# A change to a kernel

A Trainium2 kernel in raw Bass. Each change is traced through the code before it is run; then its result is given, and at the end why.

## The inputs

From the reference program:

~~~python
kernel_name = 'mk_decoder_postln_d2_seqx_r8_daa6f8'
~~~

The reference program's inputs, by name, type and shape:

~~~text
x: float32 [64, 64, 128]
ctx_1024: float32 [64, 64, 128]
mask_BxS2_bk0: bool [64, 64]
L0_attn_Wq: float32 [128, 128]
L0_attn_bq: float32 [128]
L0_attn_Wk: float32 [128, 128]
L0_attn_bk: float32 [128]
L0_attn_Wv: float32 [128, 128]
L0_attn_bv: float32 [128]
L0_attn_Wo: float32 [128, 128]
L0_attn_bo: float32 [128]
L0_attn_rel_bias: float32 [16, 257]
L0_xattn_Wq: float32 [128, 128]
L0_xattn_Wk: float32 [128, 128]
L0_xattn_Wv: float32 [128, 128]
L0_xattn_Wo: float32 [128, 128]
L0_ffn_Ws1: float32 [128, 64]
L0_ffn_Ws2: float32 [64, 128]
L0_ffn_W1: float32 [8, 128, 64]
L0_ffn_W2: float32 [8, 64, 128]
L0_ffn_Wr: float32 [128, 8]
L1_attn_proj_mat: float32 [8, 128]
L1_attn_Wq: float32 [128, 128]
L1_attn_bq: float32 [128]
L1_attn_Wk: float32 [128, 128]
L1_attn_bk: float32 [128]
L1_attn_Wv: float32 [128, 128]
L1_attn_bv: float32 [128]
L1_attn_Wo: float32 [128, 128]
L1_attn_bo: float32 [128]
L1_xattn_g1: float32 [128]
L1_xattn_b1: float32 [128]
L1_xattn_g2: float32 [128]
L1_xattn_b2: float32 [128]
L1_xattn_Wq: float32 [128, 1024]
L1_xattn_Wkv: float32 [128, 2048]
L1_xattn_Wout: float32 [1024, 128]
L1_ffn_norm1_w: float32 [128]
L1_ffn_w1: float32 [512, 128]
L1_ffn_act_scale: float32 [1]
L1_ffn_act_bias: float32 [1]
L1_ffn_norm2_w: float32 [512]
L1_ffn_w2: float32 [128, 512]
~~~

## The kernel

This version passes the check below. Parts that the changes do not touch are left out, as marked.

~~~python
from contextlib import ExitStack
import numpy as np
import concourse.bass as bass
from concourse import mybir
F32 = mybir.dt.float32
BF16 = mybir.dt.bfloat16
I32 = mybir.dt.int32
ALU = mybir.AluOpType
ACT = mybir.ActivationFunctionType
AX = mybir.AxisListType
P = 128
S = 64
B = 64
H = 16
DH = 8
NT = B * S // P
T = 4
# ... lines 18 to 22 left out
CONST = {"ident": P, "headmask": H, "cos": S, "sin": S}
# ... lines 24 to 37 left out
class Count:
    def __init__(self, i, per):
        self.i, self.per = i, per
    def __call__(self, n):
        assert 1 <= n <= self.per
        return self.i * self.per + n
# ... lines 44 to 53 left out
def residual_step(nc, c, norm, step, tile, t, branch, x):
    step(nc.vector.tensor_tensor(norm.sums[:, t, :], branch, x, ALU.add))
# ... lines 56 to 58 left out
def residual_group(nc, c, norm, step, i, branch, x):
    step(nc.vector.tensor_tensor(norm.sums[:, :, :], branch, x, ALU.add))
    for t in range(T):
        last = nc.vector.bn_stats(norm.stats[:, t, :], norm.sums[:, t, :])
# ... lines 63 to 65 left out
        last = nc.vector.bn_aggr(norm.moments[:, t, :], norm.stats[:, t, :])
# ... lines 67 to 70 left out
def attention_phase(nc, ctx, c, name, cross):
    sb = lambda n, shape, dt=F32: ctx.enter_context(nc.sbuf_tensor(f"{name}_{n}", shape, dt))
# ... lines 73 to 75 left out
    stream, moments, rstd, ps = c["stream"], c["moments"], c["rstd"], c["psum"]
    pre = "c_" if cross else "a_"
    scale = float(DH) ** -0.5
# ... lines 79 to 95 left out
    names = ("staged xT_ps xT_sb proj_ps proj_sb v_ps v_sb kx scores softening shifted exped pT_ps pT_sb pv_ps inverse "
# ... lines 97 to 99 left out
    with nc.Block() as block:
# ... lines 101 to 108 left out
        def _(pe):
            def columns_of(g):
                pe.wait_ge(s["staged"], Count(g, 1)(1))
                for t in range(T):
                    last = nc.tensor.transpose(ps[:, 0, t * P:(t + 1) * P], xs[:, t, :], k("ident"))
                last.then_inc(s["xT_ps"], 1)
# ... lines 115 to 119 left out
            def project_in(g):
                pe.wait_ge(s["xT_sb"], Count(g, 1)(1))
# ... lines 122 to 129 left out
            def values(g):
# ... lines 131 to 136 left out
                last.then_inc(s["v_ps"], 1)
            def scores(g, t):
# ... lines 139 to 142 left out
                elif t == 1:
                    pe.wait_ge(s["v_sb"], Count(g, 1)(1))
# ... lines 145 to 208 left out
        def _(act):
            def columns_of(g):
                act.wait_ge(s["xT_ps"], Count(g, 1)(1))
                nc.scalar.copy(xT[:, :], ps[:, 0, :]).then_inc(s["xT_sb"], 1)
# ... lines 213 to 215 left out
            def project_in(g):
                if not cross:
                    act.wait_ge(s["proj_ps"], Count(g, 1)(1))
                    nc.scalar.activation(KT[:, :], ps[:, 0, :], ACT.Identity, bias=w("a_bk")).then_inc(s["proj_sb"], 1)
                    nc.scalar.activation(QT[:, :], ps[:, 1, :], ACT.Identity, bias=c["bq_scaled"][:, :],
                                         scale=scale).then_inc(s["proj_sb"], 1)
            def exponent(g, t):
                act.wait_ge(s["shifted"], Count(g, T)(t + 1))
                nc.scalar.activation(prob[:, t % 2, :, :], prob[:, t % 2, :, :], ACT.Exp,
                                     scale=scale if cross else 1.0).then_inc(s["exped"], 1)
# ... lines 226 to 253 left out
        def _(dve):
            def stage(g):
                for t in range(T):
                    tile = g * T + t
                    last = nc.vector.tensor_scalar(xs[:, t, :], stream[:, bass.ds(tile, 1), :],
                                                   moments[:, bass.ds(tile, 1), 0], rstd[:, bass.ds(tile, 1)],
                                                   ALU.subtract, ALU.mult)
                last.then_inc(s["staged"], 1)
                dve.wait_ge(s["staged"], Count(g, 1)(1))
                if cross:
                    nc.vector.tensor_scalar(stream[:, bass.ds(g * T, T), :], xs[:, :, :], 1.0, None, ALU.mult)
                else:
                    nc.vector.tensor_tensor(stream[:, bass.ds(g * T, T), :], xs[:, :, :],
                                            w("a_bo").unsqueeze(1).to_broadcast([P, T, P]), ALU.add)
            def rope(g):
                dve.wait_ge(s["proj_ps"], Count(g, 1)(1))
                for n, tab in enumerate(("cos", "sin", "cos", "sin")):
# ... lines 271 to 274 left out
            def values(g):
                dve.wait_ge(s["v_ps"], Count(g, 1)(1))
                for q in range(2):
                    for par in range(2):
# ... lines 279 to 282 left out
                        else:
                            bv = w("a_bv")[par * S:(par + 1) * S, :].rearrange("p (j e d) -> p j e d", e=2, d=DH)[:, :, par, :]
                            last = nc.vector.tensor_tensor(dst, src, bv.unsqueeze(1).to_broadcast([S, 4, PAIRS, DH]), ALU.add)
                last.then_inc(s["v_sb"], 1)
            def soften(g, t):
# ... lines 288 to 292 left out
                if not cross:
                    step(nc.vector.tensor_tensor(prob[:, t % 2, :, :], sc, c["relbias"][:, :, :], ALU.add))
                    sc = prob[:, t % 2, :, :]
                step(nc.vector.tensor_reduce(top[:, t % 2, :], sc, AX.X, ALU.max))
                nc.vector.tensor_tensor(prob[:, t % 2, :, :], sc, top[:, t % 2, :].unsqueeze(2).to_broadcast([P, H, S]),
                                        ALU.subtract).then_inc(s["shifted"], 1)
# ... lines 299 to 339 left out
        def _(pool):
            def keys(g, t):
                if t == 0:
                    if cross:
                        pool.wait_ge(s["roped"], Count(g, 1)(1))
                        nc.gpsimd.tensor_tensor(KT[:, :], ropes[:, 2, :], ropes[:, 3, :], ALU.add).then_inc(s["proj_sb"], 1)
                        nc.gpsimd.tensor_tensor(QT[:, :], ropes[:, 0, :], ropes[:, 1, :], ALU.add).then_inc(s["proj_sb"], 1)
# ... lines 347 to 364 left out
def stage_tiles(nc, c, xs, i):
    for t in range(T):
        tile = i * T + t
        last = nc.vector.tensor_scalar(xs[:, t, :], c["stream"][:, bass.ds(tile, 1), :], c["moments"][:, bass.ds(tile, 1), 0],
                                       c["rstd"][:, bass.ds(tile, 1)], ALU.subtract, ALU.mult)
    return last
def experts_phase(nc, ctx, c, name):
    sb = lambda n, shape, dt=F32: ctx.enter_context(nc.sbuf_tensor(f"{name}_{n}", shape, dt))
    s = {n: c["sem"](f"{name}_{n}") for n in (
        "staged xT_ps xT_sb logits_ps pad_zero gap expgap prob up pick relu_done gated hidden down_ps down_sb y_ps "
        "steps tile_done turn_done").split()}
    w, ps = c["w"], c["psum"]
# ... lines 377 to 384 left out
    with nc.Block() as block:
        @block.tensor
        def _(pe):
            pe.wait_ge(s["pad_zero"], 1)
            with pe.Fori(0, G) as i:
                one, up, down = Count(i, 1), Count(i, C + 1), Count(i, C)
                pe.wait_ge(s["staged"], one(1))
                for t in range(T):
                    last = nc.tensor.transpose(ps[:, 0, t * P:(t + 1) * P], xs[:, t, :], c["const"]("ident"))
                last.then_inc(s["xT_ps"], 1)
                pe.wait_ge(s["xT_sb"], one(1))
# ... lines 396 to 414 left out
                raise_(1)
                pick(0)
                pick(1)
                for n in range(C + 1):
                    if n + 2 < C + 1:
                        raise_(n + 2)
                    if n + 2 < C:
                        pick(n + 2)
                    pe.wait_ge(s["hidden"], up(n + 1))
                    last = nc.tensor.matmul(ps[:, 6, :], w("e_w2")[:, n * P:(n + 1) * P], hid[:, n, :],
                                            start=(n == 0), stop=(n == C))
                last.then_inc(s["down_ps"], 1)
                pe.wait_ge(s["down_sb"], one(1))
                for t in range(T):
                    last = nc.tensor.transpose(ps[:, 7, t * P:(t + 1) * P], yT[:, t * P:(t + 1) * P], c["const"]("ident"))
                last.then_inc(s["y_ps"], 1)
                pe.wait_ge(s["turn_done"], one(1))
        @block.scalar
        def _(act):
            with act.Fori(0, G) as i:
                one, up, down = Count(i, 1), Count(i, C + 1), Count(i, C)
                act.wait_ge(s["xT_ps"], one(1))
                nc.scalar.copy(xT[:, :], ps[:, 0, :]).then_inc(s["xT_sb"], 1)
                act.wait_ge(s["gap"], one(1))
                nc.scalar.activation(gap[:, :], gap[:, :], ACT.Exp).then_inc(s["expgap"], 1)
                def relu_of(n):
                    rows = P if n < C else F
                    act.wait_ge(s["up"], up(n + 1))
                    if 2 <= n < C:
                        act.wait_ge(s["gated"], down(n - 1))
                    nc.scalar.activation(relu[0:rows, n % 2, :], ps[0:rows, 2 + n % 2, :], ACT.Relu).then_inc(s["relu_done"], 1)
                relu_of(0)
                for n in range(C + 1):
                    if n + 1 <= C:
                        if n + 1 == C:
                            act.wait_ge(s["gated"], down(C - 1))
                        relu_of(n + 1)
                    if n < C:
                        act.wait_ge(s["gated"], down(n + 1))
                        nc.scalar.activation(hid[:, n, :], gated[:, n % 2, :], ACT.Square).then_inc(s["hidden"], 1)
                    else:
                        act.wait_ge(s["relu_done"], up(C + 1))
                        nc.scalar.activation(hid[0:F, n, :], relu[0:F, n % 2, :], ACT.Square).then_inc(s["hidden"], 1)
                act.wait_ge(s["down_ps"], one(1))
                nc.scalar.copy(yT[:, :], ps[:, 6, :]).then_inc(s["down_sb"], 1)
                act.wait_ge(s["turn_done"], one(1))
        @block.vector
        def _(dve):
            nc.vector.memset(hid[:, C, :], 0.0).then_inc(s["pad_zero"], 1)
            with dve.Fori(0, G) as i:
                one, up, down = Count(i, 1), Count(i, C + 1), Count(i, C)
                step = Chain(dve, s["steps"], i, STEPS)
                stage_tiles(nc, c, xs, i).then_inc(s["staged"], 1)
                dve.wait_ge(s["logits_ps"], one(1))
                nc.vector.tensor_scalar(logits[:, :, :], ps[:, 1, 0:T * E].rearrange("p (t e) -> p t e", e=E), 1.0, None, ALU.mult)
                for t in range(T):
                    last = nc.vector.max(best[:, t, :], ps[:, 1, t * E:(t + 1) * E])
                step(last)
                nc.vector.tensor_tensor(gap[:, :], best[:, :, 1], best[:, :, 0], ALU.subtract).then_inc(s["gap"], 1)
                step(nc.vector.tensor_tensor(chosen[:, :, :], logits[:, :, :], best[:, :, 0:1].to_broadcast([P, T, E]), ALU.is_equal))
                dve.wait_ge(s["expgap"], one(1))
                step(nc.vector.tensor_scalar(gap[:, :], gap[:, :], 1.0, None, ALU.add))
                step(nc.vector.reciprocal(gap[:, :], gap[:, :]))
                step(nc.vector.tensor_scalar(gap[:, :], gap[:, :], 1.0, None, ALU.is_ge))
                nc.vector.tensor_tensor(prob[:, :, :, :], chosen[:, :, :].unsqueeze(3).to_broadcast([P, T, E, F]),
                                        gap[:, :].unsqueeze(2).unsqueeze(3).to_broadcast([P, T, E, F]), ALU.mult).then_inc(s["prob"], 1)
                for n in range(C):
                    dve.wait_ge(s["relu_done"], up(n + 1))
                    dve.wait_ge(s["pick"], down(n + 1))
                    if n >= 2:
                        dve.wait_ge(s["hidden"], up(n - 1))
                    nc.vector.tensor_tensor(gated[:, n % 2, :], ps[:, 4 + n % 2, :], relu[:, n % 2, :], ALU.mult).then_inc(s["gated"], 1)
                for t in range(T):
                    if t == 0:
                        dve.wait_ge(s["y_ps"], one(1))
                    residual_step(nc, c, norm, step, i * T + t, t, ps[:, 7, t * P:(t + 1) * P], xs[:, t, :]).then_inc(s["tile_done"], 1)
                dve.wait_ge(s["tile_done"], Count(i, T)(T))
                assert step.n == STEPS, step.n
                keep_moments(nc, c, norm, i).then_inc(s["turn_done"], 1)
                dve.wait_ge(s["turn_done"], one(1))
# ... lines 495 to 501 stand in the diff
    Q4 = H // 4
    UNIT = 1024
    KU = H * M // UNIT
    UPG = T * KU + Q4 * 2
    MAGIC = 1.5 * 2.0 ** 23
    TWO_PI, HALF_PI = 6.2831850, 1.5707962
    xs, xT, norm = sb("xs", [P, T, P]), sb("xT", [P, T * P]), Norm(sb)
# ... lines 509 to 514 stand in the diff
    kvs = sb("kvs", [P, Q4, 2, M])
    kvm = sb("kvm", [P, T, Q4, 2, P])
    oT, yT = sb("oT", [P, Q4, T * P]), sb("yT", [P, T * P])
    half_pi, qb, vb = sb("half_pi", [P, 1]), sb("qb", [P, 1]), sb("vb", [P, P])
    kb = sb("kb", [P, 1])
    turn_scale = float(DH) ** -0.5 / (2 * np.pi)
    with nc.Block() as block:
        @block.tensor
        def _(pe):
            def columns_of(g):
                pe.wait_ge(s["staged"], Count(g, 1)(1))
                for t in range(T):
                    last = nc.tensor.transpose(ps[:, 6, t * P:(t + 1) * P], xs[:, t, :], c["const"]("ident"))
                last.then_inc(s["xT_ps"], 1)
            def keys_and_values(g):
                pe.wait_ge(s["xT_sb"], Count(g, 1)(1))
                nc.tensor.matmul(ps[:, 7, :], w("f_wk"), xT[:, :], start=True, stop=True).then_inc(s["k_ps"], 1)
                for t in range(T):
                    last = nc.tensor.matmul(ps[:, 6, t * P:(t + 1) * P], xT[:, t * P:(t + 1) * P], w("f_wv"), start=True, stop=True)
                last.then_inc(s["v_ps"], 1)
            def queries(g):
                pe.wait_ge(s["k_sb"], Count(g, 1)(1))
                nc.tensor.matmul(ps[:, 7, :], w("f_wq"), xT[:, :], start=True, stop=True).then_inc(s["q_ps"], 1)
            def angles(g, n):
                unit = Count(g, UPG)
                if n == 0:
                    pe.wait_ge(s["k_sb"], Count(g, 1)(1))
                if n == T * KU:
                    pe.wait_ge(s["q_sb"], Count(g, 1)(1))
                if n >= 2:
                    pe.wait_ge(s["reduced"], unit(n - 1))
                for q in range(2):
                    out = ps[:, 2 * (n % 2) + q, :]
                    if n < T * KU:
                        t, u = divmod(n, KU)
                        h = u * 8 + q * 4
                        last = nc.tensor.matmul(out, kT[:, t * P:(t + 1) * P], projX[:, h:h + 4, :], start=True, stop=True)
# ... lines 552 to 569 stand in the diff
                    pe.wait_ge(s["kvT_sb"], Count(g, T)(t))
                for q in range(Q4):
                    for e in range(2):
                        n = 2 * q + e
                        last = nc.tensor.transpose(ps[:, 6 + n // 4, (n % 4) * P:(n % 4 + 1) * P], kvs[:, q, e, :], c["const"]("ident"))
                last.then_inc(s["kvT_ps"], 1)
            def outputs(g, q):
                pe.wait_ge(s["feats"], Count(g, UPG)(T * KU + 2 * q + 2))
                if q == 0:
                    pe.wait_ge(s["kvT_sb"], Count(g, T)(T))
                if q >= 2:
                    pe.wait_ge(s["o_sb"], Count(g, Q4)(q - 1))
                for t in range(T):
                    for e in range(2):
                        for r in range(4):
                            last = nc.tensor.matmul(ps[32 * r:32 * r + 32, 4 + q % 2, t * P:(t + 1) * P],
                                                    kvm[:, t, q, e, 32 * r:32 * r + 32], qf[:, q % 2, r, e, t * P:(t + 1) * P],
                                                    start=(e == 0), stop=(e == 1))
                last.then_inc(s["o_ps"], 1)
            def combine(g):
                for par in range(2):
                    for q in range(Q4):
                        if par == 0:
                            pe.wait_ge(s["o_sb"], Count(g, Q4)(q + 1))
                        at = (par * Q4 + q) * P
                        toks = oT[:, q, :].rearrange("p (t b s) -> p t b s", b=2, s=S)[:, :, par, :]
                        last = nc.tensor.matmul(ps[:, 6, par * 256:(par + 1) * 256], w("f_wo")[:, at:at + P], toks,
                                                start=(q == 0), stop=(q == Q4 - 1))
                last.then_inc(s["y_ps"], 1)
                pe.wait_ge(s["yT_sb"], Count(g, 1)(1))
                for t in range(T):
                    last = nc.tensor.transpose(ps[:, 7, t * P:(t + 1) * P], yT[:, t * P:(t + 1) * P], c["const"]("ident"))
                last.then_inc(s["yt_ps"], 1)
# ... lines 603 to 610 stand in the diff
                for q in range(Q4):
                    for n in (T * KU + 2 * q + 2, T * KU + 2 * q + 3):
                        if n < UPG:
                            angles(g, n)
                        elif ahead:
                            pe.wait_ge(s["reduced"], Count(g, UPG)(n - 1))
                            angles(g + 1, n - UPG)
                    if ahead and q == 0:
                        pe.wait_ge(s["kvT_sb"], Count(g, T)(T))
                        columns_of(g + 1)
                    if ahead and q == 1:
                        keys_and_values(g + 1)
                    if ahead and q == 2:
                        queries(g + 1)
                    outputs(g, q)
                if ahead:
                    pe.wait_ge(s["v_sb"], Count(g + 1, 1)(1))
                    pe.wait_ge(s["q_sb"], Count(g + 1, 1)(1))
                combine(g)
                if ahead:
                    pe.wait_ge(s["out_read"], Count(g, 1)(1))
            pe.wait_ge(s["consts"], 6)
            columns_of(0)
            keys_and_values(0)
            queries(0)
            angles(0, 0)
            angles(0, 1)
            with pe.Fori(0, G - 1) as g:
                main(g, True)
            main(G - 1, False)
        @block.scalar
        def _(act):
            nc.scalar.mul(qb[:, :], w("f_bq"), turn_scale).then_inc(s["consts"], 1)
            nc.scalar.mul(kb[:, :], w("f_bk"), turn_scale).then_inc(s["consts"], 1)
            nc.scalar.mul(vb[:, :], w("f_bv"), 1.0 / M).then_inc(s["consts"], 1)
            act.wait_ge(s["consts"], 6)
# ... lines 647 to 652 stand in the diff
                if n < T * KU:
                    if n >= 2 and n % KU == 0:
                        act.wait_ge(s["kv_ps"], Count(g, T)(n // KU))
                    sin, cos = feats[:, n % 2, :, 1, :], feats[:, n % 2, :, 0, :]
                    view = lambda a: a.rearrange("p (h m) -> p h m", m=M)
                else:
                    v = n - T * KU
                    if v >= 4 and v % 2 == 0:
                        act.wait_ge(s["o_ps"], Count(g, Q4)(v // 2 - 1))
# ... lines 662 to 668 stand in the diff
                act.wait_ge(s["kv_ps"], Count(g, T)(t + 1))
                if t >= 1:
                    act.wait_ge(s["kvT_ps"], Count(g, T)(t))
# ... lines 672 to 677 stand in the diff
                    if ahead and n == T * KU + 1:
                        columns_of(g + 1)
                act.wait_ge(s["y_ps"], Count(g, 1)(1))
                nc.scalar.copy(yT[:, :].rearrange("p (t b s) -> p b t s", b=2, s=S),
                               ps[:, 6, :].rearrange("p (b t s) -> p b t s", b=2, s=S)).then_inc(s["yT_sb"], 1)
            columns_of(0)
            with act.Fori(0, G - 1) as g:
                main(g, True)
            main(G - 1, False)
        @block.vector
        def _(dve):
            nc.vector.memset(half_pi[:, :], HALF_PI).then_inc(s["consts"], 1)
            nc.vector.memset(vS[:, :, :, :], 0.0).then_inc(s["consts"], 1)
            dve.wait_ge(s["consts"], 6)
            def stage(g):
                stage_tiles(nc, c, xs, g).then_inc(s["staged"], 1)
                dve.wait_ge(s["staged"], Count(g, 1)(1))
                nc.vector.tensor_tensor(c["stream"][:, bass.ds(g * T, T), :], xs[:, :, :],
                                        w("f_bo").unsqueeze(1).to_broadcast([P, T, P]), ALU.add)
            def keys(g):
                dve.wait_ge(s["k_ps"], Count(g, 1)(1))
                nc.vector.tensor_scalar(kT[:, :], ps[:, 7, :], turn_scale, kb[:, :], ALU.mult, ALU.add).then_inc(s["k_sb"], 1)
            def values(g):
                dve.wait_ge(s["v_ps"], Count(g, 1)(1))
                for b in range(2):
                    half = slice(b * S, (b + 1) * S)
                    last = nc.vector.scalar_tensor_tensor(
                        vS[half, :, :, b * DH:(b + 1) * DH], ps[half, 6, :].rearrange("p (t h d) -> p t h d", h=H, d=DH), 1.0 / M,
                        vb[half, :].rearrange("p (h d) -> p h d", d=DH).unsqueeze(1).to_broadcast([S, T, H, DH]), ALU.mult, ALU.add)
                last.then_inc(s["v_sb"], 1)
            def queries(g):
# ... lines 709 to 721 stand in the diff
            def keep_kv(g, t):
                dve.wait_ge(s["kvT_ps"], Count(g, T)(t + 1))
                nc.vector.tensor_copy(kvm[:, t, :, :, :], ps[:, 6:8, :].rearrange("p a (b e m) -> p (a b) e m", b=2, e=2)).then_inc(s["kvT_sb"], 1)
            def keep_o(g, q):
                dve.wait_ge(s["o_ps"], Count(g, Q4)(q + 1))
                nc.vector.tensor_copy(oT[:, q, :], ps[:, 4 + q % 2, :]).then_inc(s["o_sb"], 1)
            def main(g, ahead):
                for n in range(2, UPG + (2 if ahead else 0)):
                    if n < UPG:
                        reduce_(g, n, Count(g, UPG)(n + 1))
                    else:
                        dve.wait_ge(s["feats"], Count(g, UPG)(n - 1))
                        reduce_(g + 1, n - UPG, Count(g + 1, UPG)(n - UPG + 1))
                    if n < T * KU and n % 2 == 1 and n >= 5:
                        keep_kv(g, (n - 5) // 2)
                    v = n - T * KU
                    if v == 0:
                        keep_kv(g, T - 2)
                        if ahead:
                            stage(g + 1)
                    if v == 2:
                        keep_kv(g, T - 1)
                    if ahead and v == 5:
                        keys(g + 1)
                        values(g + 1)
                    if v >= 4 and v % 2 == 0 and v < 8:
                        keep_o(g, v // 2 - 2)
                    if ahead and v == 7:
                        queries(g + 1)
                keep_o(g, Q4 - 2)
                keep_o(g, Q4 - 1)
                dve.wait_ge(s["yt_ps"], Count(g, 1)(1))
                residual_group(nc, c, norm, Chain(dve, s["steps"], g, 3), g, ps[:, 7, :].rearrange("p (t d) -> p t d", d=P),
                               c["stream"][:, bass.ds(g * T, T), :]).then_inc(s["out_read"], 1)
            stage(0)
            keys(0)
            values(0)
            queries(0)
            reduce_(0, 0, 1)
            reduce_(0, 1, 2)
            with dve.Fori(0, G - 1) as g:
                main(g, True)
            main(G - 1, False)
        @block.gpsimd
        def _(pool):
            nc.gpsimd.tensor_tensor(projX[:, :, :], w("f_proj").unsqueeze(1).to_broadcast([P, H, M]),
                                    c["const"]("headmask").unsqueeze(2).to_broadcast([P, H, M]), ALU.mult).then_inc(s["consts"], 1)
def latents_phase(nc, ctx, c, name):
    sb = lambda n, shape, dt=F32: ctx.enter_context(nc.sbuf_tensor(f"{name}_{n}", shape, dt))
    s = {n: c["sem"](f"{name}_{n}") for n in (
        "mats_in ab_ps ab_sb stats2 root2 ctx_in prep prep_steps consts staged scaled latT_ps latT_sb ctxT_ps XT_sb X_ps X_sb "
        "th_ps th_sb th16 rough top diag scores exped sums share px_ps px_sb recip y_ps yT_sb yt_ps steps out_read prep0 prep1 prep2 taken XT16").split()}
    w, ps = c["w"], c["psum"]
    norm = Norm(sb)
    lat, cx = sb("lat", [P, T, P]), sb("cx", [P, T, P])
    momc = sb("momc", [P, NT, 2])
    rstd2, rstdc = sb("rstd2", [P, NT]), sb("rstdc", [P, NT])
    keep, drop, bias = sb("keep", [P, NT]), sb("drop", [P, NT]), sb("bias", [P, B])
    A, N = sb("A", [P, H, P]), sb("N", [P, H, P])
    ident, ident16 = c["const"]("ident"), c["ident16"]
    ones16, ones32 = sb("ones16", [P, P], BF16), sb("ones32", [P, P])
    with ExitStack() as early:
        load = lambda n, shape, dt=F32: early.enter_context(nc.sbuf_tensor(f"{name}_{n}", shape, dt))
        mats = load("mats", [P, 4, PAIRS, P])
        cs = load("cs", [P, NT, P])
        mask = load("mask", [P, NT + B], mybir.dt.uint8)
        stats, momt = load("stats2", [P, T, 6]), load("momt", [P, T, 2])
        with nc.Block() as block:
            @block.sync
            def _(sp):
                sp.dma_start(mats[:, :, :, :], c["l_mats"]).then_inc(s["mats_in"], 16)
                sp.dma_start(mask[:, :], c["mask"]).then_inc(s["mats_in"], 16)
                sp.dma_start(cs[:, :, :], c["ctx"]).then_inc(s["ctx_in"], 16)
            @block.tensor
            def _(pe):
                pe.wait_ge(s["mats_in"], 32)
                for h in range(H):
                    if h == 8:
                        pe.wait_ge(s["ab_sb"], 4)
                    par = h % 2
# ... lines 802 to 808 left out
            def _(act):
                for q in range(2):
                    act.wait_ge(s["ab_ps"], q + 1)
                    for par in range(2):
                        heads = slice(8 * q + par, 8 * q + 8, 2)
                        nc.scalar.activation(A[:, heads, :], ps[:, par, :].rearrange("p (h d) -> p h d", d=P), ACT.Copy,
                                             scale=0.125).then_inc(s["ab_sb"], 1)
# ... lines 816 to 820 left out
            def _(dve):
# ... lines 822 to 825 left out
                nc.vector.tensor_scalar(drop[:, :], mask[:, 0:NT], -1.0, 1.0, ALU.mult, ALU.add)
                nc.vector.tensor_scalar(bias[:, :], mask[:, NT:NT + B], 1e30, 1e30, ALU.mult, ALU.subtract)
# ... lines 828 to 831 left out
                nc.vector.tensor_scalar(rstd2[:, :], rstd2[:, :], LN_EPS, None, ALU.add)
# ... lines 833 to 844 left out
                nc.vector.tensor_scalar(rstdc[:, :], momc[:, :, 1], LN_EPS, None, ALU.add).then_inc(s["stats2"], 1)
# ... lines 846 to 865 left out
    with nc.Block() as block:
# ... lines 867 to 873 left out
        def _(pe):
            def heads(g, gathered):
                one, head = Count(g, 1), Count(g, H)
                pe.wait_ge(s["staged"], one(1))
# ... lines 878 to 970 left out
        def _(act):
# ... lines 972 to 982 left out
            def main(g):
                batch = Count(g, GB)
                for b in range(GB):
# ... lines 986 to 988 left out
                    nc.scalar.activation(prob[:, b % 4, :, :], ps[:, 2:4, :], ACT.Exp,
                                         bias=bias_now[:, b:b + 1]).then_inc(s["exped"], 1)
# ... lines 991 to 1001 left out
        def _(dve):
            def prepare(g, after):
# ... lines 1004 to 1006 left out
                for t in range(T):
                    tile = g * T + t
                    nc.vector.tensor_scalar(lat[:, t, :], c["stream"][:, bass.ds(tile, 1), :], c["moments"][:, bass.ds(tile, 1), 0],
                                            rstd2[:, bass.ds(tile, 1)], ALU.subtract, ALU.mult)
                    nc.vector.tensor_scalar(xs[:, t, :], c["stream"][:, bass.ds(tile, 1), :], c["moments"][:, bass.ds(tile, 1), 0],
                                            c["rstd"][:, bass.ds(tile, 1)], ALU.subtract, ALU.mult)
                for t in range(T):
                    tile = g * T + t
                    last = nc.vector.tensor_scalar(cx[:, t, :], craw[:, t, :], momc[:, bass.ds(tile, 1), 0],
                                                   rstdc[:, bass.ds(tile, 1)], ALU.subtract, ALU.mult)
# ... lines 1017 to 1064 left out
            nc.vector.tensor_scalar(bias_now[:, :], bias[:, 0:GB], 1.0, None, ALU.mult)
            heads(0, None)
            start(0)
            with dve.Fori(0, G - 1) as g:
                main(g, True)
                dve.wait_ge(s["exped"], Count(g, GB)(GB))
                nc.vector.tensor_scalar(bias_now[:, :], bias[:, bass.ds((g + 1) * GB, GB)], 1.0, None, ALU.mult)
# ... lines 1072 to 1079 left out
        def _(pool):
            wide = lambda a: a.unsqueeze(1).to_broadcast([P, T, P])
            group = lambda a, g: a[:, bass.ds(g * T, T)].unsqueeze(2).to_broadcast([P, T, P])
            def prepare(g, part):
# ... lines 1084 to 1088 left out
                elif part == 2:
                    pool.wait_ge(s["prep0"], Count(g, 1)(1))
                    nc.gpsimd.tensor_tensor(lat[:, :, :], gx[:, 0, :, :], wide(w("l_b2")), ALU.add)
                elif part == 3:
                    nc.gpsimd.tensor_tensor(cx[:, :, :], gx[:, 1, :, :], wide(w("l_b1")), ALU.add).then_inc(s["prep1"], 1)
# ... lines 1094 to 1098 left out
                elif part == 6:
                    pool.wait_ge(s["prep2"], Count(g, 1)(1))
                    nc.gpsimd.tensor_tensor(cx[:, :, :], gx[:, 0, :, :], gx[:, 1, :, :], ALU.add).then_inc(s["staged"], 1)
# ... lines 1102 to 1135 left out
def bitlinear_phase(nc, ctx, c, name):
    sb = lambda n, shape, dt=F32: ctx.enter_context(nc.sbuf_tensor(f"{name}_{n}", shape, dt))
    s = {n: c["sem"](f"{name}_{n}") for n in (
        "mags mag_ps quant ws_ready staged ss1 root1 x_ready x_ps x_sb h_ps r_sb h_sb g_sb ss2 root2 q_ready q_ps q_sb y_ps "
        "tile_done turn_done steps wsteps taken out1").split()}
    w, ps = c["w"], c["psum"]
    HID = 512
    HC = HID // P
    MAGIC = 1.5 * 2.0 ** 23
# ... lines 1145 to 1157 left out
    def quantise(link, values, out, scales, deqs, biggest, width, weight_mean):
# ... lines 1159 to 1166 left out
        return nc.vector.tensor_scalar(out, values, MAGIC, MAGIC, ALU.add, ALU.subtract)
    with nc.Block() as block:
        def down(pe, per_tile, t):
            pe.wait_ge(s["q_sb"], per_tile(t + 1))
# ... lines 1171 to 1176 left out
        def _(pe):
# ... lines 1178 to 1180 left out
            with pe.Fori(0, G) as i:
# ... lines 1182 to 1191 left out
                for t in range(T):
                    if t >= 2:
                        pe.wait_ge(s["q_sb"], per_tile(t - 1))
# ... lines 1195 to 1197 left out
                    last.then_inc(s["q_ps"], 1)
# ... lines 1199 to 1203 left out
        def _(act):
            with act.Fori(0, G) as i:
                one, per_tile = Count(i, 1), Count(i, T)
                act.wait_ge(s["staged"], one(1))
# ... lines 1208 to 1211 left out
                nc.scalar.activation(ss1[:, :], ss1[:, :], ACT.Sqrt, bias=eps[:, :], scale=1.0 / P).then_inc(s["root1"], 1)
                act.wait_ge(s["x_ps"], one(1))
                nc.scalar.copy(xiT[:, :], ps[:, 0, :]).then_inc(s["x_sb"], 1)
                for t in range(T):
                    act.wait_ge(s["h_ps"], per_tile(t + 1))
                    nc.scalar.activation(r[:, t, :], ps[:, 1 + t, :], ACT.Relu, scale=deq[:, t:t + 1]).then_inc(s["r_sb"], 1)
# ... lines 1218 to 1226 left out
                nc.scalar.activation(ss2[:, :], ss2[:, :], ACT.Sqrt, bias=eps[:, :], scale=1.0 / HID).then_inc(s["root2"], 1)
                for t in range(T):
                    act.wait_ge(s["q_ps"], per_tile(t + 1))
                    nc.scalar.copy(hiT[:, t % 2, :], ps[:, 5 + t % 2, :]).then_inc(s["q_sb"], 1)
                act.wait_ge(s["turn_done"], one(1))
        @block.vector
        def _(dve):
# ... lines 1234 to 1236 left out
            for n in range(2):
                last = nc.vector.tensor_reduce(mags[:, n:n + 1], raw[n], AX.X, ALU.add, apply_absolute_value=True)
# ... lines 1239 to 1245 left out
            early(nc.vector.tensor_scalar(wtmp[:, :, :], wtmp[:, :, :], MAGIC, MAGIC, ALU.add, ALU.subtract))
            nc.vector.tensor_scalar(wq[:, :, :], wtmp[:, :, :], -1.0, 1.0, ALU.max, ALU.min).then_inc(s["quant"], 1)
            dve.wait_ge(s["quant"], 1)
            with dve.Fori(0, G) as i:
# ... lines 1250 to 1252 left out
                stage_tiles(nc, c, xs, i).then_inc(s["staged"], 1)
# ... lines 1254 to 1258 left out
                for t in range(T):
                    dve.wait_ge(s["h_sb"], per_tile(t + 1))
                    nc.vector.tensor_scalar(hh[:, t, :], r[:, t, :], w("b_as"), w("b_ab"), ALU.mult, ALU.add).then_inc(s["g_sb"], 1)
# ... lines 1262 to 1274 left out
def norm_phase(nc, ctx, c, name):
# ... lines 1276 to 1278 left out
    with nc.Block() as block:
        @block.vector
        def _(dve):
            nc.vector.tensor_scalar(rstd[:, :], c["moments"][:, :, 1], LN_EPS, None, ALU.add).then_inc(var_ready, 1)
# ... lines 1283 to 1288 left out
def output_phase(nc, ctx, c, out):
# ... lines 1290 to 1293 left out
    with nc.Block() as block:
        @block.vector
        def _(dve):
            with dve.Fori(0, NT) as i:
                nc.vector.tensor_scalar(y[:, bass.ds(i, 1), :], c["stream"][:, bass.ds(i, 1), :], c["moments"][:, bass.ds(i, 1), 0],
                                        c["rstd"][:, bass.ds(i, 1)], ALU.subtract, ALU.mult).then_inc(normed, 1)
# ... lines 1300 to 1305 left out
def build(nc, ins, out, upto=6, start=0):
# ... lines 1307 to 1309 left out
    with ExitStack() as ctx:
        sb = lambda n, shape, dt=F32: ctx.enter_context(nc.sbuf_tensor(n, shape, dt))
# ... lines 1312 to 1357 left out
        for n, phase in enumerate(phases[:upto]):
# ... lines 1359 to 1362 left out
            with ExitStack() as own:
                phase(own)
                norm_phase(nc, own, c, f"n{n}")
                phase_end()
        early_room.close()
        with ExitStack() as own:
            output_phase(nc, own, c, out)
def laid_out(inp):
# ... lines 1371 to 1406 left out
    t = {
        "ident": np.eye(P), "headmask": np.arange(P)[:, None] // DH == np.arange(H), "cos": np.cos(angle),
        "sin": np.where(d[:, None] < DH // 2, -np.sin(angle), np.sin(angle)),
# ... lines 1410 to 1427 left out
~~~

## The check

Each version is built for the chip and then run in the instruction-level simulator with its race detector on. The run must end, and the outputs must be finite and agree with the reference within bounds. A version can fail by a data race, a semaphore race, a deadlock, NaN or inf, wrong values, a read of memory that it has not written, or a refusal by the build. The simulator fills memory that was never written with NaN and refuses most reads of bytes that still belong to an earlier tile.

## Change 1, to the kernel above

~~~diff
--- before.py
+++ after.py
@@ -495,7 +495,7 @@
 def fourier_phase(nc, ctx, c, name):
     sb = lambda n, shape, dt=F32: ctx.enter_context(nc.sbuf_tensor(f"{name}_{n}", shape, dt))
     s = {n: c["sem"](f"{name}_{n}") for n in (
-        "consts staged xT_ps xT_sb k_ps k_sb v_ps v_sb q_ps q_sb z_ps reduced rounded wrapped feats kv_ps kv_sb kvT_ps kvT_sb o_ps o_sb "
+        "consts staged xT_ps xT_sb k_ps k_sb v_ps v_sb q_ps q_sb z_ps reduced rounded whole wrapped feats kv_ps kv_sb kvT_ps kvT_sb o_ps o_sb "
         "y_ps yT_sb yt_ps steps out_read").split()}
     w, ps = c["w"], c["psum"]
     M = 128
@@ -509,6 +509,8 @@
     qT, kT = sb("qT", [P, T * P]), sb("kT", [P, T * P])
     projX = sb("projX", [P, H, M])
     vS = sb("vS", [P, T, H, 32])
+    rounded = sb("rounded", [P, UNIT])
+    BY_SCALAR = (2, 5, 8, 10, 12, 14)
     whole, frac, wrap = sb("whole", [P, UNIT]), sb("frac", [P, 2, UNIT]), sb("wrap", [P, 2, UNIT])
     feats = sb("feats", [P, 2, 8, 2, M])
     qf = sb("qf", [P, 2, 4, 2, T * P])
@@ -552,18 +554,18 @@
                     else:
                         last = nc.tensor.matmul(out, projX[:, 2 * (n - T * KU) + q, :], qT[:, :], start=True, stop=True)
                 last.then_inc(s["z_ps"], 1)
-            def key_values(g, t):
-                if t >= 1:
+            def key_values(g, t, u):
+                if t >= 1 and u == 0:
                     pe.wait_ge(s["kv_sb"], Count(g, T)(t))
-                for u in range(KU):
-                    pe.wait_ge(s["feats"], Count(g, UPG)(t * KU + u + 1))
-                    if t == 0 and u == 0:
-                        pe.wait_ge(s["v_sb"], Count(g, 1)(1))
-                    for h in range(8 * u, 8 * u + 8):
-                        q, r = divmod(h, 4)
-                        last = nc.tensor.matmul(ps[32 * r:32 * r + 32, 4 + q // 2, (q % 2) * 256:(q % 2 + 1) * 256],
-                                                vS[:, t, h, :], feats[:, (t * KU + u) % 2, h % 8, :, :], start=True, stop=True)
-                last.then_inc(s["kv_ps"], 1)
+                pe.wait_ge(s["feats"], Count(g, UPG)(t * KU + u + 1))
+                if t == 0 and u == 0:
+                    pe.wait_ge(s["v_sb"], Count(g, 1)(1))
+                for h in range(8 * u, 8 * u + 8):
+                    q, r = divmod(h, 4)
+                    last = nc.tensor.matmul(ps[32 * r:32 * r + 32, 4 + q // 2, (q % 2) * 256:(q % 2 + 1) * 256],
+                                            vS[:, t, h, :], feats[:, (t * KU + u) % 2, h % 8, :, :], start=True, stop=True)
+                if u == KU - 1:
+                    last.then_inc(s["kv_ps"], 1)
             def turn_key_values(g, t):
                 pe.wait_ge(s["kv_sb"], Count(g, T)(t + 1))
                 if t >= 1:
@@ -603,8 +605,9 @@
             def main(g, ahead):
                 for t in range(T):
                     angles(g, 2 * t + 2)
-                    key_values(g, t)
+                    key_values(g, t, 0)
                     angles(g, 2 * t + 3)
+                    key_values(g, t, 1)
                     if t >= 1:
                         turn_key_values(g, t - 1)
                 turn_key_values(g, T - 1)
@@ -647,6 +650,13 @@
             def columns_of(g):
                 act.wait_ge(s["xT_ps"], Count(g, 1)(1))
                 nc.scalar.copy(xT[:, :], ps[:, 6, :]).then_inc(s["xT_sb"], 1)
+            def round_(g, n):
+                unit = Count(g, UPG)
+                act.wait_ge(s["z_ps"], unit(n + 1))
+                if n > BY_SCALAR[0]:
+                    act.wait_ge(s["reduced"], unit(max(m for m in BY_SCALAR if m < n) + 1))
+                nc.scalar.activation(rounded[:, :], ps[:, 2 * (n % 2):2 * (n % 2) + 2, :].rearrange("p a b -> p (a b)"),
+                                     ACT.Copy, bias=MAGIC).then_inc(s["rounded"], 1)
             def features(g, n):
                 unit = Count(g, UPG)
                 act.wait_ge(s["reduced"], unit(n + 1))
@@ -662,7 +672,7 @@
                     h = (v % 2) * 2
                     sin, cos = qf[:, (v // 2) % 2, h:h + 2, 1, :], qf[:, (v // 2) % 2, h:h + 2, 0, :]
                     view = lambda a: a.rearrange("p (h m) -> p h m", h=2)
-                nc.scalar.activation(sin, view(frac[:, n % 2, :]), ACT.Sin, scale=TWO_PI)
+                nc.scalar.activation(sin, view(frac[:, n % 2, :]), ACT.Sin, scale=-TWO_PI if n in BY_SCALAR else TWO_PI)
                 act.wait_ge(s["wrapped"], unit(n + 1))
                 nc.scalar.activation(cos, view(wrap[:, n % 2, :]), ACT.Sin, bias=half_pi[:, :], scale=-TWO_PI).then_inc(s["feats"], 1)
             def keep_kv(g, t):
@@ -672,6 +682,8 @@
                 nc.scalar.copy(kvs[:, :, :, :], ps[:, 4:6, :].rearrange("p a (b e m) -> p (a b) e m", b=2, e=2)).then_inc(s["kv_sb"], 1)
             def main(g, ahead):
                 for n in range(UPG):
+                    if n + 2 in BY_SCALAR:
+                        round_(g, n + 2)
                     features(g, n)
                     if n <= T * KU and n % 2 == 0 and n >= 2:
                         keep_kv(g, n // 2 - 1)
@@ -709,13 +721,21 @@
                 dve.wait_ge(s["q_ps"], Count(g, 1)(1))
                 nc.vector.tensor_scalar(qT[:, :], ps[:, 7, :], turn_scale, qb[:, :], ALU.mult, ALU.add).then_inc(s["q_sb"], 1)
             def reduce_(g, n, unit):
-                dve.wait_ge(s["z_ps"], unit)
                 z = ps[:, 2 * (n % 2):2 * (n % 2) + 2, :].rearrange("p a b -> p (a b)")
-                nc.vector.tensor_scalar(whole[:, :], z, MAGIC, MAGIC, ALU.add, ALU.subtract).then_inc(s["rounded"], 1)
-                dve.wait_ge(s["rounded"], unit)
+                if n in BY_SCALAR:
+                    dve.wait_ge(s["rounded"], Count(g, len(BY_SCALAR))(BY_SCALAR.index(n) + 1))
+                else:
+                    dve.wait_ge(s["z_ps"], unit)
+                    own = Count(g, UPG - len(BY_SCALAR))(n + 1 - sum(m < n for m in BY_SCALAR))
+                    nc.vector.tensor_scalar(whole[:, :], z, MAGIC, MAGIC, ALU.add, ALU.subtract).then_inc(s["whole"], 1)
+                    dve.wait_ge(s["whole"], own)
                 if n >= 2:
                     dve.wait_ge(s["feats"], Count(g, UPG)(n - 1))
-                nc.vector.tensor_tensor(frac[:, n % 2, :], z, whole[:, :], ALU.subtract).then_inc(s["reduced"], 1)
+                if n in BY_SCALAR:
+                    nc.vector.scalar_tensor_tensor(frac[:, n % 2, :], rounded[:, :], MAGIC, z, ALU.subtract, ALU.subtract
+                                                   ).then_inc(s["reduced"], 1)
+                else:
+                    nc.vector.tensor_tensor(frac[:, n % 2, :], z, whole[:, :], ALU.subtract).then_inc(s["reduced"], 1)
                 dve.wait_ge(s["reduced"], unit)
                 nc.vector.tensor_scalar(wrap[:, n % 2, :].bitcast(I32), frac[:, n % 2, :].bitcast(I32), 0x7FFFFFFF, None,
                                         ALU.bitwise_and).then_inc(s["wrapped"], 1)
~~~

### Trace

1. Hunks in order.
 - Semaphore list: adds `whole`. `rounded` now belongs to the scalar units.
 - Buffers: adds `rounded` [P, 1024] fp32 (4 KiB per partition) and `BY_SCALAR = (2, 5, 8, 10, 12, 14)`.
 - PE `key_values(g, t, u)`: split into halves over banks 4 and 5, with `kv_ps` raised at u == KU-1.
 - PE `main`: calls the halves after `angles(2t+2)` and `angles(2t+3)`.
 - ACT `round_`: reads banks 2*(n%2) and the next one, writes `rounded`, raises `s["rounded"]`.
 - ACT `features`: sine scale is negated for the scalar units.
 - ACT `main`: calls `round_(g, n + 2)` before `features(g, n)`.
 - DVE `reduce_`: takes two paths, with `s["whole"]` for its own units and `scalar_tensor_tensor` for the scalar units.

2. Constants: KU = 16*128/1024 = 2, UPG = 4*2 + 4*2 = 16, T*KU = 8. G is 8 if it is NT/T = 32/4 (its line is not printed). Units 0..7 are keys and 8..15 are queries.

3. Are the counts of `whole` right? `own` = n + 1 minus the scalar units below n. This gives n=0:1, 1:2, 3:3, 4:4, 6:5, 7:6, 9:7, 11:8, 13:9, 15:10. There are ten increments per group and Count has per = 10. `rounded` has six per group with indices 1..6. `reduce_(g + 1, 0 or 1)` passes g+1 and takes the `whole` path, so it continues at 10(g+1)+1. The counts agree.

4. Sign and value: the scalar path gives (z+MAGIC) - MAGIC - z = round(z) - z, the negative of the old frac. The sine scale -TWO_PI restores it. `wrap` masks the sign bit, so the cosine is unaffected. ScalarE computes in fp32 and writes fp32, so z + MAGIC rounds to an integer as before.

5. Operands: `ACT.Copy, bias=MAGIC` reads PSUM and writes fp32 SBUF. The `scalar_tensor_tensor` has `rounded` in SBUF and z in PSUM, hence one PSUM tensor input, which the Trainium skill's page on PSUM allows (at most one). `rounded` is written before DVE reads it, by the wait `dve.wait_ge(s["rounded"], ...)`.

6. Can ACT overwrite `rounded` while DVE still reads it? For n=5 ACT waits for `reduced` 3 (unit 2), for n=8 `reduced` 6, for n=10 `reduced` 9. For n=2 of a later group, ACT has passed `reduced` 16 of the earlier group in `features(g-1, 15)`, which covers unit 14. Ordered.

7. Do ACT and DVE collide on a z bank? For a scalar unit, DVE touches z only after `rounded`, and ACT touches it only after `z_ps`. PE rewrites the pair after `reduced` of unit n-2, which lies after both reads. The other pair of banks may be in use at that moment, but those are different banks.

8. The split `key_values`: u=0 covers heads 0..7, bank 4. u=1 covers heads 8..15, bank 5. The wait on `kv_sb` at u=0 stays ahead of both. `v_sb` is waited on at t=0, u=0. The `feats` waits are units 2t and 2t+1. `kv_ps` rises after the second half, and matmuls complete in program order per the Trainium skill's page on TensorE, so it covers both halves.

9. Can ACT's earlier wait in `round_` block something that PE needs first? Group 0, by call.
 - ACT n=0: `round_(2)` waits for `z_ps` 3, from `angles(2)`, the first item of PE `main`. It needs `reduced` 1, which DVE gives in its prologue. Passes.
 - ACT n=3: `round_(5)` waits for `z_ps` 6. Before `angles(5)`, PE runs `key_values(1, 0)`, which needs `kv_sb` 1 (ACT keep_kv(0) at n=2, already issued) and `feats` 3 (unit 2, done). `reduced` 4 needs DVE unit 3, which needs `feats` 2. Passes.
 - ACT n=6: `round_(8)` waits for `z_ps` 9. Before `angles(8)`, PE runs `key_values(2, 1)` (`feats` 6, done) and `turn_key_values(1)` (`kv_sb` 2 from ACT n=4, `kvT_sb` 1 from DVE at n=5). `reduced` 7 comes from DVE unit 6. `q_sb` 1 is given in the prologue. Passes.

10. ACT n=8: `if n + 2 in BY_SCALAR` is true for 10, so `round_(g, 10)` waits `act.wait_ge(s["z_ps"], unit(11))` before `features(g, 8)` and before `keep_kv(g, 3)`, which that trip issues last. The 11th `z_ps` comes only from `angles(g, 10)`.

11. Where is `angles(g, 10)` in PE's stream? The t loop issues up to `angles(9)`, `key_values(3, 1)` and `turn_key_values(2)`. Then comes `turn_key_values(g, T - 1)`, and only after it the q loop, whose first item is n = T*KU + 2 = 10. `turn_key_values(g, 3)` opens with `pe.wait_ge(s["kv_sb"], Count(g, T)(t + 1))`, the value 4.

12. Who gives the fourth `kv_sb`? Only ACT `keep_kv(g, t)`, `.then_inc(s["kv_sb"], 1)`, one per call. The calls fall at n = 2, 4, 6, 8 with t = n//2 - 1, so t=3 falls in the trip n=8, after `round_(g, 10)`. When ACT reaches that wait, `kv_sb` is 3 and `z_ps` is 10. ACT waits for z_ps 11, PE stands at kv_sb 4, and each is behind the other in its own queue. DVE cannot help: it raises neither semaphore. Before the change ACT had no such early wait on `z_ps` at n=8, so `features(8)` and `keep_kv(3)` ran freely.

13. Could a different order on the queues avoid it? Both waits are in program order on their engines' streams, and no tile framework reorders raw code. The cycle is met in group 0 on every schedule.

14. Later calls for completeness: n=10 and n=12 concern `angles(12)` and `angles(14)`, behind `outputs(g, 0)` and `outputs(g, 1)`, which need `feats` 10 and 12. Those come from units 9 and 11, already issued by ACT. They would not add a cycle.

15. Weighing: no unordered access appears on the way to ACT's trip n=8, and the operand forms look legal. The space total cannot be formed from the printed lines. The circular wait between `z_ps` 11 and `kv_sb` 4 is certain, so the run is expected to stop in the first group of the Fourier phase.

Verdict before the run: it deadlocks (chance of passing: 3 in 100).

### Result

The version deadlocked.

~~~text
DeadlockException: Deadlock detected!
simulate(): machine quiescent with 5 timeline(s) still parked — deadlock:
  Core 0: ACT waits for PE, PE waits for ACT.
  The program has branches, so an instruction said to be still to come may never run.
  Core 0: ACT is stuck at I-2954 (EventSemaphore, just before kernel.py:658): f_z_ps (Sem111) is 10 and must be >= 11. PE I-2171 (Matmult, kernel.py:553) adds 1 on each pass of its loop, and PE is stuck in that loop at I-2326; 29 more instructions would add to it.
  Core 0: PE is stuck at I-2326 (EventSemaphore, just before kernel.py:576): f_kv_sb (Sem118) is 3 and must be >= 4. ACT I-2900 (TensorCopy, kernel.py:682) adds 1 on each pass of its loop, and ACT is stuck in that loop at I-2954; 7 more instructions would add to it.
  Core 0: SP is stuck at I-3618 (EventSemaphore): barrier_Pool_Activation_PE_DVE_SP_release (Sem97) is 0 and must be >= 1. PL I-3621 (EventSemaphore) would add 4, but comes 1 instruction after I-3620, where PL is stuck; 10 more instructions would add to it.
  Core 0: DVE is stuck at I-3348 (EventSemaphore, just before kernel.py:735): f_rounded (Sem113) is 3 and must be >= 4. ACT I-2877 (Activation, kernel.py:658) adds 1 on each pass of its loop, and ACT is stuck in that loop at I-2954; 11 more instructions would add to it.
  Core 0: PL is stuck at I-3620 (EventSemaphore, just after kernel.py:787): barrier_Pool_Activation_PE_DVE_SP_gather (Sem96) is 1 and must be >= 4. SP I-3640 (Drain) would add 1, but comes 1 instruction after I-3618, where SP is stuck; 42 more instructions would add to it.
~~~

## Trying a fix

Step 12 found it: ACT holds `f_z_ps` at 10 of 11 in `round_(g, 10)`, PE holds `f_kv_sb` at 3 of 4. A repair must issue `keep_kv(g, 3)` first. Placing `round_` after `keep_kv` keeps every ScalarE rounding; the other engines' waits are consequences.

~~~diff
--- before.py
+++ after.py
@@ -683,9 +683,9 @@
             def main(g, ahead):
                 for n in range(UPG):
-                    if n + 2 in BY_SCALAR:
-                        round_(g, n + 2)
                     features(g, n)
                     if n <= T * KU and n % 2 == 0 and n >= 2:
                         keep_kv(g, n // 2 - 1)
+                    if n + 2 in BY_SCALAR:
+                        round_(g, n + 2)
                     if ahead and n == T * KU + 1:
                         columns_of(g + 1)
~~~

ACT raises `kv_sb` 4 before it waits for `z_ps` 11, so PE passes `turn_key_values(g, 3)` and reaches `angles(g, 10)`. The new order delays DVE's unit n+2, but `features(g, n)` and `keep_kv` need only units up to n+1 from DVE. Calls for 12 and 14 need `feats` 10 and 12, already issued. Counts and space are unchanged. What remains is a hidden race or value fault in code after the old stop; none was found. Chance of passing: 90 in 100.

The patched version passed the check.

The run confirms that the Fourier phase ends and its values agree, in the simulator only; the patched version was not run on a chip. The patch cures the circular wait and keeps all six ScalarE roundings. It gives up their place ahead of `features(g, n)` on ACT's queue for all six units, although only unit 10's call stood in the cycle. Delaying that call alone is another place to mend, which no run tested. The try's sentence that a repair must issue `keep_kv(g, 3)` first is too strict: by the printed waits, PE could issue `angles(g, 10)` ahead of `turn_key_values(g, 3)`, since it needs only `reduced` 9, which DVE gives from unit 8.

## Why change 1 failed

The rule is that an engine's queue runs in program order, so a wait must not stand in front of the increment on which its own producer depends. It follows from the code's waits. Before the change DVE did this rounding and held the early wait on `z_ps`, while ACT first needed unit 10 in `features(g, 10)`, after all its `keep_kv` calls.

A chip would hang too (not run): the code's waits cannot be met, and the Trainium skill's hang page lists unsatisfiable semaphore waits as a cause.

The trace in hindsight. The forecast of a deadlock was right, and steps 10 to 12 decided it. Step 14 names only the `feats` waits. `outputs(g, 0)` also waits for `kvT_sb` 4, which DVE gives after `reduce_` of unit 10, and `keys_and_values(g + 1)` waits for `xT_sb`, which ACT gives at n=9. Both come in time by the printed waits. The pass of the patched version does not test that conclusion for the order of change 1, because the patch issues the calls for units 12 and 14 later. The pass does support the closed checks in steps 3 to 8 on counts, sign, operands and reuse of `rounded`, in the simulator only. Step 2 marks the value of G as conditional because its line is left out; the deadlock in group 0 does not rest on it. Step 4 takes the rounding of Copy with a bias of MAGIC from general fp32 behaviour, and the patched version agrees.

To carry over. When work is moved to another engine and issued units ahead, find the producer of its new wait and list every wait in front of that producer. Check that none needs something the moved-to engine issues only after the new wait, especially where a loop ends and the issue order changes.
